# A change to a kernel

A Trainium2 kernel in raw Bass. Each change is traced through the code before it is run; then its result is given, and at the end why.

## The inputs

From the reference program:

~~~python
kernel_name = 'mk_seq_preln_d1_jaxref_r4_826e3a'
_drawn_inputs = setup_inputs
def setup_inputs(seed: int=0):
    np.random.seed(seed)
    _w = jnp.asarray
    def _L0_attn_setup():
        import jax, jax.numpy as jnp
        import numpy as np
        import math
        B, N, E, D = (4, 2048, 256, 64)
        key = jax.random.key(seed)
        kx, kq, kk, kv, ko = jax.random.split(key, 5)
        x = jax.random.normal(kx, (B, N, E), dtype=jnp.float32)
        wq = jnp.sign(jax.random.normal(kq, (D, E), dtype=jnp.float32)) / math.sqrt(E)
        wk = jnp.sign(jax.random.normal(kk, (D, E), dtype=jnp.float32)) / math.sqrt(E)
        wv = jnp.sign(jax.random.normal(kv, (D, E), dtype=jnp.float32)) / math.sqrt(E)
        wo = jnp.sign(jax.random.normal(ko, (E, D), dtype=jnp.float32)) / math.sqrt(D)
        return {'x': x, 'wq': wq, 'wk': wk, 'wv': wv, 'wo': wo}
    _L0_attn_in = _L0_attn_setup()
    def _L0_ffn_setup():
        import jax, jax.numpy as jnp
        import numpy as np
        import math
        BETA = 0.9
        THRESHOLD = 1.0
        NUM_STEPS = 5
        ALPHA = 2.0
        @jax.custom_vjp
        def spike_fn(u):
            return (u > 0).astype(u.dtype)
        def _spike_fwd(u):
            return (spike_fn(u), u)
        def _spike_bwd(u, g):
            s = jnp.pi / 2.0 * ALPHA * u
            return (g * (ALPHA / 2.0) / (1.0 + s * s),)
        spike_fn.defvjp(_spike_fwd, _spike_bwd)
        key = jax.random.key(seed)
        k1, k2, k3 = jax.random.split(key, 3)
        n_embd = 256
        x = jax.random.normal(k1, (4, 512, n_embd), dtype=jnp.float32)
        W_fc = jax.random.normal(k2, (4 * n_embd, n_embd), dtype=jnp.float32) / math.sqrt(n_embd)
        W_proj = jax.random.normal(k3, (n_embd, 4 * n_embd), dtype=jnp.float32) / math.sqrt(4 * n_embd)
        return {'x': x, 'W_fc': W_fc, 'W_proj': W_proj}
    _L0_ffn_in = _L0_ffn_setup()
    _d = {'L0_attn_x': _L0_attn_in['x'], 'L0_attn_wq': _L0_attn_in['wq'], 'L0_attn_wk': _L0_attn_in['wk'], 'L0_attn_wv': _L0_attn_in['wv'], 'L0_attn_wo': _L0_attn_in['wo'], 'L0_ffn_W_fc': _L0_ffn_in['W_fc'], 'L0_ffn_W_proj': _L0_ffn_in['W_proj']}
    _x0 = _d['L0_attn_x']
    _d['L0_attn_x'] = jax.random.normal(jax.random.fold_in(jax.random.key(seed), 1), (8, 1024, 256), dtype=_x0.dtype)
    del _x0
    return _d
def setup_inputs(seed=0):
    import zlib
    import numpy as np
    out = dict(_drawn_inputs(seed))
    spreads = {}
    factors = {}
    for name, (base, spread) in spreads.items():
        noise = np.random.default_rng([zlib.crc32(name.encode()), seed]).standard_normal(out[name].shape)
        drawn = base * np.exp(spread * noise) if base else spread * noise
        out[name] = jnp.asarray(drawn.astype(out[name].dtype))
    for name, factor in factors.items():
        out[name] = (out[name] * factor).astype(out[name].dtype)
    return out
~~~

## The kernel

This version passes the check below. Parts that the changes do not touch are left out, as marked.

~~~python
import concourse.bass as bass
from concourse import mybir
from contextlib import ExitStack
import math
import numpy as np
BATCHES, SEQ, EMB, HEAD, HID = 8, 1024, 256, 64, 1024
P = 128
GROUP = 512
TILES = GROUP // P
GROUPS = BATCHES * SEQ // GROUP
PER_BATCH = SEQ // GROUP
EC = EMB // P
FC = HID // P
GE = TILES * EMB
RING = 4
EPS = 1e-5
ATT_SCALE = math.sqrt(3.0 / HEAD)
BETA, THRESHOLD, NUM_STEPS = 0.9, 1.0, 5
UNROLL = 4
# ... lines 20 to 22 left out
def spike_counts(y):
    y, one = np.float32(y), np.float32(1.0)
    mem, count = np.float32(0.0), 0
    for _ in range(NUM_STEPS):
        reset = one if mem > np.float32(THRESHOLD) else np.float32(0.0)
        mem = np.float32(np.float32(np.float32(BETA) * mem) + y) - reset * np.float32(THRESHOLD)
        count += int(mem > np.float32(THRESHOLD))
    return count
def spike_thresholds():
    found = []
    for n in range(1, NUM_STEPS + 1):
        low, high = (int(np.float32(v).view(np.int32)) for v in (0.01, 4.0))
        while high - low > 1:
            mid = (low + high) // 2
            if spike_counts(np.int32(mid).view(np.float32)) >= n:
                high = mid
            else:
# ... lines 40 to 50 stand in the diff
            return ctx.enter_context(nc.sbuf_tensor(name, shape, dt))
        def bank(name):
            return ctx.enter_context(nc.psum_tensor(name, [P, 512], f32))
        def sem(name):
            return ctx.enter_context(nc.semaphore(name))
        wkv_raw = sb("wkv_raw", [P, EC * 2 * HEAD])
        wqq_raw = sb("wqq_raw", [P, EC * 2 * HEAD])
        wo2 = sb("wo2", [P, EMB])
        wkv_h, wkv_l = (sb(f"wkv_{s}", [P, EC, 2 * HEAD], f32r) for s in "hl")
        wqq_h, wqq_l = (sb(f"wqq_{s}", [P, EC, 2 * HEAD], f32r) for s in "hl")
# ... lines 61 to 74 stand in the diff
        eo_h, eo_l = (sb(f"eo_{s}", [P, EMB], f32r) for s in "hl")
        relu = sb("relu", [P, 2, GROUP])
        hid = sb("hid", [P, 4, GROUP])
        hid_h, hid_l = (sb(f"hid_{s}", [P, 2, FC, GROUP], f32r) for s in "hl")
        wup_raw = hid[:, :, :].rearrange("p s n -> p (s n)")
        wdn_raw = x1[:, 2:4, :].rearrange("p s n -> p (s n)")
        cnt = sb("cnt", [P, 2, 2, EMB])
        credit = sb("credit", [P, 1 + RING + 2])
# ... lines 83 to 97 stand in the diff
            return {0: work_ps[1], 2: y_ps[1]}.get(n, work_ps[0]) if isinstance(r, int) else work_ps[0]
        def kv_bank(r, n):
# ... lines 100 to 109 stand in the diff
        wdn_high, wdn_ready = sem("wdn_high"), sem("wdn_ready")
        stats_done = [sem(f"stats{n}_done") for n in (1, 2)]
# ... lines 112 to 123 stand in the diff
        att_done, x1_ready = sem("att_done"), sem("x1_ready")
        up_done, relu_done, hid_done = sem("up_done"), sem("relu_done"), sem("hid_done")
        hid_high, hid_ready = sem("hid_high"), sem("hid_ready")
        y_done, count_step, out_ready = sem("y_done"), sem("count_step"), sem("out_ready")
        last_y_done, last_step = sem("last_y_done"), sem("last_step")
        y_free = sem("y_free")
        def counted(r, first, per_round):
            assert first > 0 or isinstance(r, int), first
            return r * per_round + first
        def upto(r, n, per=1, plus=0):
            return counted(r, per * n + plus, per * UNROLL)
        def upto_batches(r, n):
# ... lines 136 to 141 stand in the diff
            with eng.Fori(0, LOOPS) as r:
                for j in range(UNROLL):
                    step(r, FIRST + j)
            for i in range(LAST, GROUPS + 1):
                step(0, i)
        def there(r, n):
            return not isinstance(r, int) or 0 <= n < GROUPS
        def is_first(r, i):
            return isinstance(r, int) and i == 0
        def is_last(r, n):
            return isinstance(r, int) and n == GROUPS - 1
        def lane(r, n, which):
            return 1 if isinstance(r, int) and n == 1 else which
# ... lines 155 to 157 left out
        @block.sync
        def _(sp):
            def load(r, n):
# ... lines 161 to 166 stand in the diff
            def store_last(first, end):
                sp.wait_ge(last_step, end * (NUM_STEPS + 1))
                n, cols = GROUPS - 1, slice(first * EMB, end * EMB)
                sp.dma_start(out_d[n, :, cols], x1[:, n % RING, cols]).then_inc(x1_free[n % RING], 16)
# ... lines 171 to 189 stand in the diff
            with sp.Fori(0, loops) as r:
                for j in range(UNROLL):
                    step(r, FIRST + j)
            for i in range(FIRST + UNROLL * loops, GROUPS):
# ... lines 194 to 197 left out
            for n, s in enumerate(x1_free):
                sp.wait_ge(s, 16 * (GROUPS // RING + 1 + 2 * (n == (GROUPS - 1) % RING)))
# ... lines 200 to 205 stand in the diff
                                    pattern=[[-1, P]], channel_multiplier=1).then_inc(ident_ready, 1)
            pool.wait_ge(half_ready, 1)
# ... lines 208 to 220 stand in the diff
                                        ALU.subtract).then_inc(hid_ready, 1)
            def step(r, i):
                for c in range(FC):
                    if c == 1 and there(r, i + 3):
                        inverse_deviation(r, i + 3, 0)
                    if c == 4 and there(r, i + 1):
# ... lines 227 to 233 stand in the diff
            low_half_of_weights(wdn_high, wdn_raw, wdn_h, wdn_l, wdn_ready, 0)
            low_half_of_weights(wdn_high, wdn_raw, wdn_h, wdn_l, wdn_ready, 1)
            inverse_deviation(0, 2, 0)
            inverse_deviation(0, 0, 1)
# ... lines 238 to 245 stand in the diff
                chunks = slice(h * high.shape[1] // 2, (h + 1) * high.shape[1] // 2)
                nc.scalar.activation(high[:, chunks, :], raw.rearrange("p (k n) -> p k n", k=high.shape[1])[:, chunks, :],
                                     ACT.Copy).then_inc(out_high, 1)
            def rectify(r, i, c):
# ... lines 250 to 252 left out
                nc.scalar.activation(relu[:, c % 2, :], hid_ps[c % 2][:, :], ACT.Relu).then_inc(relu_done, 1)
# ... lines 254 to 258 left out
            def high_half(r, i, c):
                act.wait_ge(hid_done, upto(r, i, FC, c + 1))
                nc.scalar.activation(hid_h[:, i % 2, c, :], hid[:, c % 4, :], ACT.Copy).then_inc(hid_high, 1)
            def kvT_out(r, n):
                act.wait_ge(kvT_done, upto(r, n + 1))
                if there(r, n - 1):
# ... lines 265 to 274 stand in the diff
                act.wait_ge(q_done, upto(r, n + 1))
                if there(r, n - 2):
                    act.wait_ge(att_done, upto(r, n - 1))
                nc.scalar.activation(qT[:, n % 2, :], q_bank(r, n)[:, :], ACT.Copy).then_inc(q_high, 1)
            def energy_first_half(r, n):
# ... lines 280 to 282 left out
                nc.scalar.activation(energy_half[:, :], e_ps[:, 0:HEAD], ACT.Copy, scale=ATT_SCALE)\
                    .then_inc(energy_out, 1)
            def eo_high_half(r, n):
                act.wait_ge(eo_done, upto_batches(r, n + 1))
# ... lines 287 to 301 stand in the diff
                    nc.scalar.activation(x2T_h[:, n % 2, k, :], turn2_banks(r, n)[k][:, :], ACT.Copy).then_inc(x2T_high, 1)
            def first_step():
                for c in range(FC):
                    rectify(0, 0, c)
                    if c:
# ... lines 307 to 320 stand in the diff
                high_half(0, 0, FC - 1)
                kv_high_half(0, 3)
            def step(r, i):
                if is_first(r, i):
                    first_step()
                    return
                for c in range(FC):
# ... lines 328 to 334 left out
                    if there(r, i + 2) and closes_batch(i + 2):
                        if c == 1:
                            energy_first_half(r, i + 2)
# ... lines 338 to 344 stand in the diff
                        x2T_high_half(r, i + 1)
                if there(r, i):
# ... lines 347 to 357 stand in the diff
            kvT_out(0, 1)
            kv_high_half(0, 1)
            half_of_columns(w_loaded["up"], wup_raw, wup_h, wup_high, 1)
            energy_first_half(0, PER_BATCH - 1)
            q_high_half(0, 1)
            eo_high_half(0, PER_BATCH - 1)
            half_of_columns(w_loaded["down"], wdn_raw, wdn_h, wdn_high, 0)
            half_of_columns(w_loaded["down"], wdn_raw, wdn_h, wdn_high, 1)
            x2T_high_half(0, 0)
            steps(act, step)
        @block.vector
        def _(dve):
            def as_f32(half):
                return half.bitcast(f32)
            nc.vector.memset(credit[:, 0:1], 0.0).then_inc(y_free, 2)
            for n, s in enumerate(x1_free):
                nc.vector.memset(credit[:, 1 + n:2 + n], 0.0).then_inc(s, 16)
            def low_half_of_weights(out_high, raw, high, low, ready):
# ... lines 376 to 393 stand in the diff
                    last = nc.vector.bn_stats(stat[b][:, t, :], (xs, x1)[which][:, n % RING, t * EMB:(t + 1) * EMB])
                last.then_inc(stats_done[which], 1)
                dve.wait_ge(stats_done[which], upto(r, n + 1))
                nc.vector.memset(credit[:, 1 + RING + which:2 + RING + which], 0.0)
                for t in range(TILES):
                    last = nc.vector.bn_aggr(mv[b][:, t, :], stat[b][:, t, :])
                last.then_inc(aggregated[which], 1)
# ... lines 401 to 435 stand in the diff
                    last = nc.vector.tensor_tensor(x2T_l[:, n % 2, k, :], turn2_banks(r, n)[k][:, :],
                                                   as_f32(x2T_h[:, n % 2, k, :]), ALU.subtract)
                last.then_inc(x2T_ready, 1)
            def q_low_half(r, n):
                dve.wait_ge(q_high, upto(r, n + 1))
                nc.vector.tensor_tensor(qT[HEAD:P, n % 2, :], q_bank(r, n)[HEAD:P, :],
                                        as_f32(qT[HEAD:P, n % 2, :]), ALU.subtract).then_inc(q_ready, 1)
            def energy_sum(r, n):
# ... lines 444 to 446 left out
                for twice in range(2):
                    last = nc.vector.scalar_tensor_tensor(energy[:, twice, :], e_ps[:, HEAD:P], ATT_SCALE,
                                                          energy_half[:, :], ALU.mult, ALU.add)
                last.then_inc(energy_ready, 1)
# ... lines 451 to 456 left out
            def spikes(r, n, pair, ops):
                for o in ops:
# ... lines 459 to 461 left out
                    cols = slice((2 * pair + a) * EMB, (2 * pair + a + 1) * EMB)
# ... lines 463 to 479 left out
            def last_spikes(t):
                cols = slice(t * EMB, (t + 1) * EMB)
# ... lines 482 to 484 left out
                dve.wait_ge(out_ready, 2 * (GROUPS - 1))
                nc.vector.tensor_scalar(acc, y, THETA[0], None, ALU.is_gt).then_inc(last_step, 1)
                for level in range(1, NUM_STEPS):
                    dve.wait_ge(last_step, t * (NUM_STEPS + 1) + level)
                    nc.vector.scalar_tensor_tensor(acc, y, THETA[level], acc, ALU.is_gt, ALU.add)\
                        .then_inc(last_step, 1)
                dve.wait_ge(last_step, t * (NUM_STEPS + 1) + NUM_STEPS)
                nc.vector.scalar_tensor_tensor(mine, acc, 1.0 / NUM_STEPS, mine, ALU.mult, ALU.add)\
                    .then_inc(last_step, 1)
            def first_moments(r, n):
                if isinstance(r, int) and n == 0:
                    dve.wait_ge(first_pair_loaded, 16)
                else:
# ... lines 498 to 514 stand in the diff
                    first_step()
                    return
                if there(r, i + 3):
                    first_moments(r, i + 3)
                if there(r, i + 2):
# ... lines 520 to 534 stand in the diff
                    return
# ... lines 536 to 568 stand in the diff
        def _(pe):
            mm = nc.tensor.matmul
            pe.wait_ge(ident_ready, 1)
            def three(dst, a, b, start, stop):
                mm(dst, a[0], b[0], start=start, stop=False)
                mm(dst, a[0], b[1], start=False, stop=False)
                return mm(dst, a[1], b[0], start=False, stop=stop)
            def keep_warm(rounds, idle=y_ps[1]):
# ... lines 577 to 615 stand in the diff
                for t in range(TILES):
                    cols = slice(t * P, (t + 1) * P)
                    last = nc.tensor.transpose(kv_bank(r, n)[:, cols], kvT[:, cols], ident[:, :])
# ... lines 619 to 631 stand in the diff
                if not closes_batch(n):
                    if there(r, n - PER_BATCH):
                        pe.wait_ge(eo_ready, upto_batches(r, n))
                for t in range(TILES):
                    flat = [kv[:, t, s, :, :].rearrange("p h d -> p (h d)") for s in range(2)]
                    last = mm(e_ps[:, 0:P], flat[1], flat[0], start=(t == 0 and not closes_batch(n)),
                              stop=(t == TILES - 1 and closes_batch(n)))
                last.then_inc(energy_done, 1)
            def energy_times_wo(r, n):
                pe.wait_ge(energy_ready, upto_batches(r, n + 1))
                if isinstance(r, int) and n == PER_BATCH - 1:
                    pe.wait_ge(w_loaded["o"], 16)
                mm(e_ps[:, 0:EMB], energy[:, :, :].rearrange("p t d -> p (t d)"), wo2[:, :],
                   start=True, stop=True).then_inc(eo_done, 1)
            def attend(r, n):
                pe.wait_ge(eo_ready, upto_batches(r, n + PER_BATCH))
                pe.wait_ge(q_ready, upto(r, n + 2 if there(r, n + 1) and not (isinstance(r, int) and n == 1) else n + 1))
                for t in range(TILES):
# ... lines 650 to 652 left out
                    last = mm(dst, q, eo_l[:, :], start=False, stop=True)
                last.then_inc(att_done, 1)
            def project_up(r, i, c):
                if c == 0:
                    pe.wait_ge(x2T_ready, upto(r, i + 1))
# ... lines 658 to 661 left out
                for k in range(EC):
                    cols = slice(c * P, (c + 1) * P)
                    last = three(hid_ps[c % 2][:, :], (wup_h[:, k, cols], wup_l[:, k, cols]),
                                 (x2T_h[:, i % 2, k, :], x2T_l[:, i % 2, k, :]), k == 0, k == EC - 1)
                last.then_inc(up_done, 1)
            def project_down(r, n, c):
# ... lines 668 to 675 left out
                cols = slice(t * P, (t + 1) * P)
                for f in range(half * FC // 2, (half + 1) * FC // 2):
                    last = three(dst, (hid_h[:, n % 2, f, cols], hid_l[:, n % 2, f, cols]),
                                 (wdn_h[:, f, :], wdn_l[:, f, :]), f == 0, f == FC - 1)
                if c % 4 == 3:
                    last.then_inc(y_done, 1)
            def last_project_down(t, halves):
                cols = slice(t * P, (t + 1) * P)
                for half in halves:
                    pe.wait_ge(hid_ready, (GROUPS - 1) * FC + (half + 1) * FC // 2)
                    for f in range(half * FC // 2, (half + 1) * FC // 2):
                        last = three(last_banks[t][:, 0:EMB], (hid_h[:, (GROUPS - 1) % 2, f, cols],
                                                               hid_l[:, (GROUPS - 1) % 2, f, cols]),
                                     (wdn_h[:, f, :], wdn_l[:, f, :]), f == 0, f == FC - 1)
                if 1 in halves:
                    last.then_inc(last_y_done, 1)
# ... lines 692 to 699 stand in the diff
                        project_kv(0, 2)
                    if c == 3:
# ... lines 702 to 708 stand in the diff
                        turn_second(0, 1)
                    if c == 7:
                        turn_kv(0, 3)
            def step(r, i):
                if is_first(r, i):
# ... lines 714 to 723 left out
                for c in range(FC):
# ... lines 725 to 728 left out
                    if c == 0 and there(r, i + 2):
                        project_q(r, i + 2)
                    if c == 1 and there(r, i + 2):
                        energy_sum(r, i + 2)
                    if c == 2 and there(r, i + 2) and closes_batch(i + 2):
# ... lines 734 to 766 stand in the diff
    from concourse.bass_utils import run_bass_kernel_spmd
    def chunks(w):
        rows, n = w.shape
        return np.ascontiguousarray(w.reshape(rows // P, P, n).transpose(1, 0, 2).reshape(P, -1))
    x, wq, wk, wv, wo, w_fc, w_proj = (np.asarray(a) for a in (
# ... lines 772 to 777 stand in the diff
        "w_up": chunks(w_fc.T),
        "w_down": chunks(w_proj.T),
# ... lines 780 to 783 left out
    out = nc.dram_tensor("out_dram", (BATCHES * SEQ, EMB), mybir.dt.float32, kind="ExternalOutput").ap()
    build(nc, *args, out)
    r = run_bass_kernel_spmd(nc, [{f"{n}_dram": a for n, a in arrays.items()}], core_ids=[0])
    return r.results[0]["out_dram"].reshape(BATCHES, SEQ, EMB)
~~~

## The check

Each version is built for the chip and then run in the instruction-level simulator with its race detector on. The run must end, and the outputs must be finite and agree with the reference within bounds. A version can fail by a data race, a semaphore race, a deadlock, NaN or inf, wrong values, a read of memory that it has not written, or a refusal by the build. The simulator fills memory that was never written with NaN and refuses most reads of bytes that still belong to an earlier tile. The race detector takes semaphore waits and drains, with what follows from them, as order. Queue order serves between TensorE's matmuls and transposes, except in the row-tile case below; on another engine it does not order a compute instruction's write after an earlier compute instruction's read, whatever the distance. It also counts as data races, when nothing orders them, two engines on one PSUM bank and 32-partition quadrant, reads included; two matmuls from different row tiles of one tiling mode into one bank and quadrant; and two Pool instructions in which different Q7 cores both read or both write the same 16 partitions, the cores being counted from each operand's start partition. A wait on an engine's compute instruction covers its earlier compute instructions. Most reads of SBUF or PSUM bytes last written under another tensor's name are refused, padding included.

## Change 1, to the kernel above

~~~diff
--- before.py
+++ after.py
@@ -40,11 +40,12 @@
                 low = mid
         found.append(float(np.int32(low).view(np.float32)))
     return found
-def build(nc, x, w_kv, w_qq, w_o, w_up, w_down, out):
+def build(nc, x, x_turned, w_kv, w_qq, w_o, w_up, w_down, out):
     f32, f32r = mybir.dt.float32, mybir.dt.float32r
     ACT, ALU = mybir.ActivationFunctionType, mybir.AluOpType
     THETA = spike_thresholds()
     x_d = x.rearrange("(g p t) e -> g p (t e)", p=P, t=TILES)
+    xT_d = x_turned.rearrange("(g p) n -> g p n", p=P)
     out_d = out.rearrange("(g p t) e -> g p (t e)", p=P, t=TILES)
     with ExitStack() as ctx:
         def sb(name, shape, dt=f32):
@@ -61,14 +62,16 @@
         wup_h, wup_l = (sb(f"wup_{s}", [P, EC, HID], f32r) for s in "hl")
         wdn_h, wdn_l = (sb(f"wdn_{s}", [P, FC, EMB], f32r) for s in "hl")
         ident = sb("ident", [P, P])
+        averager = sb("averager", [P, P])
         xs = sb("xs", [P, RING, GE])
         x1 = sb("x1", [P, RING, GE])
-        xn = sb("xn", [P, GE])
         x2n = sb("x2n", [P, GE])
-        xnT_h, xnT_l = (sb(f"xnT_{s}", [P, 2, EC, GROUP], f32r) for s in "hl")
+        xT_h, xT_l = (sb(f"xT_{s}", [P, 2, EC, GROUP], f32r) for s in "hl")
         x2T_h, x2T_l = (sb(f"x2T_{s}", [P, 2, EC, GROUP], f32r) for s in "hl")
         qT = sb("qT", [P, 2, GROUP], f32r)
         kvT = sb("kvT", [P, GROUP])
+        kv_scaled = sb("kv_scaled", [P, GROUP])
+        xT_raw = sb("xT_raw", [P, EC, GROUP])
         kv = sb("kv", [P, TILES, 2, 2, HEAD], f32r)
         energy_half = sb("energy_half", [P, HEAD])
         energy = sb("energy", [P, 2, HEAD])
@@ -83,15 +86,18 @@
         stat = [sb(f"stat{n}", [P, TILES, 6]) for n in (1, 2)]
         mv = [sb(f"mv{n}", [P, TILES, 2]) for n in (1, 2)]
         ve = [sb(f"ve{n}", [P, TILES]) for n in (1, 2)]
-        rstd = [sb(f"rstd{n}", [P, TILES]) for n in (1, 2)]
+        rstd1 = sb("rstd1", [P, RING, TILES])
+        rstd2 = sb("rstd2", [P, TILES])
         neg_half = sb("neg_half", [P, TILES])
         hid_ps = [bank(f"hid_ps{n}") for n in range(2)]
         y_ps = [bank(f"y_ps{n}") for n in range(2)]
         work_ps = [bank(f"work_ps{n}") for n in range(2)]
         kv_ps = bank("kv_ps")
         e_ps = bank("e_ps")
-        def turn_banks(r, n):
-            return {1: hid_ps, 2: y_ps}.get(n, work_ps) if isinstance(r, int) else work_ps
+        def turned(r, n):
+            if isinstance(r, int) and n == 1:
+                return x2n[:, :].rearrange("p (k n) -> p k n", k=EC)
+            return xT_raw[:, :, :]
         def turn2_banks(r, n):
             return {0: y_ps}.get(n, work_ps) if isinstance(r, int) else work_ps
         def q_bank(r, n):
@@ -100,10 +106,13 @@
             return {1: y_ps[0]}.get(n, kv_ps) if isinstance(r, int) else kv_ps
         last_banks = work_ps + hid_ps
         first_pair_loaded = sem("first_pair_loaded")
+        xT_loaded = [sem(f"xT_loaded{n}") for n in range(2)]
         x_loaded = [sem(f"x_loaded{n}") for n in range(RING)]
         x1_free = [sem(f"x1_free{n}") for n in range(RING)]
         w_loaded = {n: sem(f"w_loaded_{n}") for n in ("kv", "qq", "o", "up", "down")}
         ident_zero, ident_ready, half_ready = sem("ident_zero"), sem("ident_ready"), sem("half_ready")
+        averager_ready, mean_done = sem("averager_ready"), sem("mean_done")
+        wkv_centred, wqq_centred = sem("wkv_centred"), sem("wqq_centred")
         wkv_high, wkv_ready = sem("wkv_high"), sem("wkv_ready")
         wqq_high, wqq_ready = sem("wqq_high"), sem("wqq_ready")
         wup_high, wup_ready = sem("wup_high"), sem("wup_ready")
@@ -112,12 +121,11 @@
         moments_ready = [sem(f"moments{n}_ready") for n in (1, 2)]
         aggregated = [sem(f"moments{n}_aggregated") for n in (1, 2)]
         rstd_ready = [sem(f"rstd{n}_ready") for n in (1, 2)]
-        norm_ready = [sem("xn_ready"), sem("x2n_ready")]
-        norm_turned = [sem("xn_turned"), sem("x2n_turned")]
-        xnT_high, xnT_ready = sem("xnT_high"), sem("xnT_ready")
+        x2n_ready, x2n_turned = sem("x2n_ready"), sem("x2n_turned")
+        xT_high, xT_ready = sem("xT_high"), sem("xT_ready")
         x2T_high, x2T_ready = sem("x2T_high"), sem("x2T_ready")
         kvT_done, kvT_ready = sem("kvT_done"), sem("kvT_ready")
-        kv_turned, kv_high, kv_ready = sem("kv_turned"), sem("kv_high"), sem("kv_ready")
+        kv_turned, kv_in_scale, kv_high, kv_ready = sem("kv_turned"), sem("kv_in_scale"), sem("kv_high"), sem("kv_ready")
         q_done, q_high, q_ready = sem("q_done"), sem("q_high"), sem("q_ready")
         energy_done, energy_out, energy_ready = sem("energy_done"), sem("energy_out"), sem("energy_ready")
         eo_done, eo_high, eo_ready = sem("eo_done"), sem("eo_high"), sem("eo_ready")
@@ -136,6 +144,8 @@
             return counted(r, n // PER_BATCH, UNROLL // PER_BATCH)
         def upto_slot(r, n):
             return counted(r, 16 * (n // RING + 1), 16 * UNROLL // RING)
+        def upto_pair(r, n):
+            return counted(r, 16 * (n // 2 + 1), 16 * UNROLL // 2)
         def steps(eng, step):
             for i in range(0, FIRST):
                 step(0, i)
@@ -161,6 +171,11 @@
                 if there(r, n - RING):
                     sp.wait_ge(x1_ready, upto(r, n - RING + 1))
                 sp.dma_start(xs[:, n % RING, :], x_d[r * UNROLL + n, :, :]).then_inc(x_loaded[n % RING], 16)
+            def load_turned(r, n):
+                if there(r, n - 2):
+                    sp.wait_ge(xT_ready, upto(r, n) if not isinstance(r, int) or n > 2 else 1)
+                sp.dma_start(turned(r, n).rearrange("p k n -> p (k n)"), xT_d[r * UNROLL + n, :, :])\
+                    .then_inc(xT_loaded[n % 2], 16)
             def store(r, n):
                 sp.wait_ge(out_ready, upto(r, n + 1, 2))
                 sp.dma_start(out_d[r * UNROLL + n, :, :], x1[:, n % RING, :]).then_inc(x1_free[n % RING], 16)
@@ -171,19 +186,25 @@
             def step(r, i):
                 if there(r, i + RING + 1):
                     load(r, i + RING + 1)
+                if there(r, i + RING) and not (isinstance(r, int) and i < 0):
+                    load_turned(r, i + RING)
                 if there(r, i - 1):
                     store(r, i - 1)
+            sp.dma_start(wkv_raw[:, :], w_kv).then_inc(w_loaded["kv"], 16)
+            load_turned(0, 0)
+            sp.dma_start(wqq_raw[:, :], w_qq).then_inc(w_loaded["qq"], 16)
             for pair, loaded in enumerate((first_pair_loaded, x_loaded[0])):
                 cols = slice(pair * GE // 2, (pair + 1) * GE // 2)
                 sp.dma_start(xs[:, 0, cols], x_d[0, :, cols]).then_inc(loaded, 16)
+            load_turned(0, 1)
             load(0, 1)
-            sp.dma_start(wkv_raw[:, :], w_kv).then_inc(w_loaded["kv"], 16)
-            sp.dma_start(wqq_raw[:, :], w_qq).then_inc(w_loaded["qq"], 16)
             sp.dma_start(wup_raw, w_up).then_inc(w_loaded["up"], 16)
             sp.dma_start(wdn_raw, w_down).then_inc(w_loaded["down"], 16)
             sp.dma_start(wo2[:, :], w_o).then_inc(w_loaded["o"], 16)
             load(0, 2)
+            load_turned(0, 2)
             load(0, 3)
+            load_turned(0, 3)
             for i in range(-1, FIRST):
                 step(0, i)
             loops = (GROUPS - RING - 1 - FIRST) // UNROLL
@@ -200,6 +221,7 @@
         @block.gpsimd
         def _(pool):
             nc.gpsimd.memset(ident[:, :], 0.0).then_inc(ident_zero, 1)
+            nc.gpsimd.memset(averager[:, :], 1.0 / EMB).then_inc(averager_ready, 1)
             nc.gpsimd.memset(neg_half[:, :], -0.5).then_inc(half_ready, 1)
             pool.wait_ge(ident_zero, 1)
             nc.gpsimd.affine_select(out=ident[:, :], in_=ident[:, :], compare_op=ALU.not_equal, fill=1.0, base=0,
@@ -208,13 +230,20 @@
             def inverse_deviation(r, n, which):
                 pool.wait_ge(moments_ready[which], upto(r, n + 1))
                 b = lane(r, n, which)
-                nc.gpsimd.tensor_tensor(rstd[b][:, :], ve[b][:, :], neg_half[:, :], ALU.pow)\
+                power = rstd2[:, :] if which else rstd1[:, n % RING, :]
+                nc.gpsimd.tensor_tensor(power, ve[b][:, :], neg_half[:, :], ALU.pow)\
                     .then_inc(rstd_ready[which], 1)
             def low_half_of_weights(out_high, raw, high, low, ready, h):
                 pool.wait_ge(out_high, h + 1)
                 chunks = slice(h * high.shape[1] // 2, (h + 1) * high.shape[1] // 2)
                 nc.gpsimd.tensor_tensor(low[:, chunks, :], raw.rearrange("p (k n) -> p k n", k=low.shape[1])[:, chunks, :],
                                         high[:, chunks, :].bitcast(f32), ALU.subtract).then_inc(ready, 1)
+            def xT_low_half(r, n):
+                for k in range(EC):
+                    pool.wait_ge(xT_high, upto(r, n, EC, k + 1))
+                    last = nc.gpsimd.tensor_tensor(xT_l[:, n % 2, k, :], turned(r, n)[:, k, :],
+                                                   xT_h[:, n % 2, k, :].bitcast(f32), ALU.subtract)
+                last.then_inc(xT_ready, 1)
             def low_half(r, i, c):
                 pool.wait_ge(hid_high, upto(r, i, FC, c + 1))
                 nc.gpsimd.tensor_tensor(hid_l[:, i % 2, c, :], hid[:, c % 4, :], hid_h[:, i % 2, c, :].bitcast(f32),
@@ -227,7 +256,9 @@
                         inverse_deviation(r, i + 1, 1)
                     if there(r, i):
                         low_half(r, i, c)
+            xT_low_half(0, 0)
             inverse_deviation(0, 0, 0)
+            xT_low_half(0, 1)
             inverse_deviation(0, 1, 0)
             low_half_of_weights(wup_high, wup_raw, wup_h, wup_l, wup_ready, 0)
             low_half_of_weights(wup_high, wup_raw, wup_h, wup_l, wup_ready, 1)
@@ -238,8 +269,8 @@
             steps(pool, step)
         @block.scalar
         def _(act):
-            def high_half_of_weights(loaded, raw, high, out_high):
-                act.wait_ge(loaded, 16)
+            def high_half_of_weights(centred, raw, high, out_high):
+                act.wait_ge(centred, 1)
                 nc.scalar.activation(high[:, :, :], raw, ACT.Copy).then_inc(out_high, 1)
             def half_of_columns(loaded, raw, high, out_high, h):
                 act.wait_ge(loaded, 16)
@@ -265,10 +296,10 @@
                     act.wait_ge(kv_turned, upto(r, n))
                 nc.scalar.activation(kvT[:, :], kv_bank(r, n)[:, :], ACT.Copy).then_inc(kvT_ready, 1)
             def kv_high_half(r, n):
-                act.wait_ge(kv_turned, upto(r, n + 1))
+                act.wait_ge(kv_in_scale, upto(r, n + 1))
                 if there(r, n - 1):
                     act.wait_ge(energy_done, upto(r, n))
-                src = kv_bank(r, n)[:, :].rearrange("p (a d) -> p a d", d=HEAD)
+                src = kv_scaled[:, :].rearrange("p (a d) -> p a d", d=HEAD)
                 dst = kv[:, :, :, 0, :].rearrange("p t s d -> p (t s) d")
                 nc.scalar.activation(dst, src, ACT.Copy).then_inc(kv_high, 1)
             def q_high_half(r, n):
@@ -287,15 +318,15 @@
                 if there(r, n - 2):
                     act.wait_ge(att_done, upto(r, n - 1))
                 nc.scalar.activation(eo_h[:, :], e_ps[:, 0:EMB], ACT.Copy).then_inc(eo_high, 1)
-            def xnT_high_half(r, n):
-                act.wait_ge(norm_turned[0], upto(r, n + 1))
+            def xT_high_half(r, n):
+                act.wait_ge(xT_loaded[n % 2], upto_pair(r, n))
                 if there(r, n - 2):
                     act.wait_ge(q_done, upto(r, n - 1))
-                    act.wait_ge(kvT_done, upto(r, n - 1))
                 for k in range(EC):
-                    nc.scalar.activation(xnT_h[:, n % 2, k, :], turn_banks(r, n)[k][:, :], ACT.Copy).then_inc(xnT_high, 1)
+                    nc.scalar.activation(xT_h[:, n % 2, k, :], turned(r, n)[:, k, :], ACT.Copy)\
+                        .then_inc(xT_high, 1)
             def x2T_high_half(r, n):
-                act.wait_ge(norm_turned[1], upto(r, n + 1))
+                act.wait_ge(x2n_turned, upto(r, n + 1))
                 if there(r, n - 2):
                     act.wait_ge(up_done, upto(r, n - 1, FC))
                 for k in range(EC):
@@ -307,14 +338,14 @@
                         high_half(0, 0, c - 1)
                     square(0, 0, c)
                     if c == 0:
-                        xnT_high_half(0, 2)
+                        xT_high_half(0, 2)
                     if c == 2:
                         kvT_out(0, 2)
                     if c == 3:
                         q_high_half(0, 2)
                     if c == 4:
                         kv_high_half(0, 2)
-                        xnT_high_half(0, 3)
+                        xT_high_half(0, 3)
                     if c == 6:
                         kvT_out(0, 3)
                         x2T_high_half(0, 1)
@@ -338,7 +369,7 @@
                         if c == 2:
                             eo_high_half(r, i + 2)
                     if c == 4 and there(r, i + 3):
-                        xnT_high_half(r, i + 3)
+                        xT_high_half(r, i + 3)
                     if c == 6 and there(r, i + 3):
                         kvT_out(r, i + 3)
                     if c == 6 and there(r, i + 1):
@@ -347,11 +378,11 @@
                     high_half(r, i, FC - 1)
                 if there(r, i + 3):
                     kv_high_half(r, i + 3)
-            high_half_of_weights(w_loaded["kv"], wkv_raw[:, :], wkv_h, wkv_high)
-            high_half_of_weights(w_loaded["qq"], wqq_raw[:, :], wqq_h, wqq_high)
-            xnT_high_half(0, 0)
+            xT_high_half(0, 0)
+            high_half_of_weights(wkv_centred, wkv_raw[:, :], wkv_h, wkv_high)
+            high_half_of_weights(wqq_centred, wqq_raw[:, :], wqq_h, wqq_high)
+            xT_high_half(0, 1)
             kvT_out(0, 0)
-            xnT_high_half(0, 1)
             kv_high_half(0, 0)
             half_of_columns(w_loaded["up"], wup_raw, wup_h, wup_high, 0)
             q_high_half(0, 0)
@@ -376,18 +407,35 @@
                 dve.wait_ge(out_high, 1)
                 nc.vector.tensor_tensor(low[:, :, :], raw.rearrange("p (k n) -> p k n", k=low.shape[1]),
                                         as_f32(high[:, :, :]), ALU.subtract).then_inc(ready, 1)
+            def centre_weights(loaded, raw, first, centred):
+                dve.wait_ge(loaded, 16)
+                dve.wait_ge(mean_done, first + 1)
+                w = raw.rearrange("p (k n) -> p k n", k=EC)
+                mean = hid_ps[first][:, 0:2 * HEAD].unsqueeze(1).broadcast_to([P, EC, 2 * HEAD])
+                nc.vector.tensor_tensor(w, w, mean, ALU.subtract).then_inc(centred, 1)
+            def kv_scale(r, n):
+                dve.wait_ge(kv_turned, upto(r, n + 1))
+                dve.wait_ge(rstd_ready[0], upto(r, n + 1))
+                if there(r, n - 1):
+                    dve.wait_ge(kv_ready, upto(r, n))
+                by_token = rstd1[:, n % RING, :].unsqueeze(2).broadcast_to([P, TILES, 2 * HEAD])
+                nc.vector.tensor_tensor(kv_scaled[:, :].rearrange("p (t d) -> p t d", t=TILES),
+                                        kv_bank(r, n)[:, :].rearrange("p (t d) -> p t d", t=TILES),
+                                        by_token, ALU.mult).then_inc(kv_in_scale, 1)
             def kv_low_half(r, n):
                 dve.wait_ge(kv_high, upto(r, n + 1))
-                src = kv_bank(r, n)[:, :].rearrange("p (a d) -> p a d", d=HEAD)
+                src = kv_scaled[:, :].rearrange("p (a d) -> p a d", d=HEAD)
                 high = kv[:, :, :, 0, :].rearrange("p t s d -> p (t s) d")
                 low = kv[:, :, :, 1, :].rearrange("p t s d -> p (t s) d")
                 nc.vector.tensor_tensor(low, src, as_f32(high), ALU.subtract).then_inc(kv_ready, 1)
             def moments(r, n, which):
                 b = lane(r, n, which)
                 if there(r, n - 1) and b == which:
-                    dve.wait_ge(norm_ready[which], upto(r, n, 2))
+                    dve.wait_ge(rstd_ready[which], upto(r, n))
+                    if which:
+                        dve.wait_ge(x2n_ready, upto(r, n, 2))
                 if isinstance(r, int) and which == 1 and n == 0:
-                    dve.wait_ge(norm_ready[0], 4)
+                    dve.wait_ge(rstd_ready[0], 2)
                 for t in range(TILES):
                     if t == TILES // 2 and isinstance(r, int) and n == 0 and which == 0:
                         dve.wait_ge(x_loaded[0], 16)
@@ -401,35 +449,34 @@
                 dve.wait_ge(aggregated[which], upto(r, n + 1))
                 nc.vector.tensor_scalar(ve[b][:, :], mv[b][:, :, 1], EPS, None, ALU.add)\
                     .then_inc(moments_ready[which], 1)
-            def normalise(r, n, which):
-                b = lane(r, n, which)
-                dve.wait_ge(rstd_ready[which], upto(r, n + 1))
-                if there(r, n - 1) and b == which:
-                    dve.wait_ge(norm_turned[which], upto(r, n))
-                if isinstance(r, int) and which == 1 and n == 0:
-                    dve.wait_ge(norm_turned[0], 2)
+            def normalise(r, n):
+                dve.wait_ge(rstd_ready[1], upto(r, n + 1))
+                if there(r, n - 1):
+                    dve.wait_ge(x2n_turned, upto(r, n))
+                else:
+                    dve.wait_ge(xT_ready, 2)
                 for t in range(TILES):
                     cols = slice(t * EMB, (t + 1) * EMB)
-                    last = nc.vector.tensor_scalar((xn, x2n)[b][:, cols], (xs, x1)[which][:, n % RING, cols],
-                                                   mv[b][:, t, 0:1], rstd[b][:, t:t + 1],
-                                                   ALU.subtract, ALU.mult)
+                    last = nc.vector.tensor_scalar(x2n[:, cols], x1[:, n % RING, cols], mv[1][:, t, 0:1],
+                                                   rstd2[:, t:t + 1], ALU.subtract, ALU.mult)
                     if t % 2:
-                        last.then_inc(norm_ready[which], 1)
+                        last.then_inc(x2n_ready, 1)
             def residual(r, n):
                 dve.wait_ge(att_done, upto(r, n + 1))
                 dve.wait_ge(x1_free[n % RING], upto_slot(r, n))
-                for k in range(2):
-                    cols = slice(k * 512, (k + 1) * 512)
-                    last = nc.vector.tensor_tensor(x1[:, n % RING, cols], work_ps[k][:, :], xs[:, n % RING, cols],
-                                                   ALU.add)
+                for t in range(TILES):
+                    cols = slice(t * EMB, (t + 1) * EMB)
+                    att = work_ps[t // 2][:, (t % 2) * EMB:(t % 2 + 1) * EMB]
+                    last = nc.vector.scalar_tensor_tensor(x1[:, n % RING, cols], att, rstd1[:, n % RING, t:t + 1],
+                                                          xs[:, n % RING, cols], ALU.mult, ALU.add)
                 last.then_inc(x1_ready, 1)
                 dve.wait_ge(x1_ready, upto(r, n + 1))
-            def xnT_low_half(r, n):
+            def xT_low_half(r, n):
                 for k in range(EC):
-                    dve.wait_ge(xnT_high, upto(r, n, EC, k + 1))
-                    last = nc.vector.tensor_tensor(xnT_l[:, n % 2, k, :], turn_banks(r, n)[k][:, :],
-                                                   as_f32(xnT_h[:, n % 2, k, :]), ALU.subtract)
-                last.then_inc(xnT_ready, 1)
+                    dve.wait_ge(xT_high, upto(r, n, EC, k + 1))
+                    last = nc.vector.tensor_tensor(xT_l[:, n % 2, k, :], turned(r, n)[:, k, :],
+                                                   as_f32(xT_h[:, n % 2, k, :]), ALU.subtract)
+                last.then_inc(xT_ready, 1)
             def x2T_low_half(r, n):
                 for k in range(EC):
                     dve.wait_ge(x2T_high, upto(r, n, EC, k + 1))
@@ -498,17 +545,18 @@
                     dve.wait_ge(x_loaded[n % RING], upto_slot(r, n))
                 moments(r, n, 0)
             def first_step():
-                normalise(0, 2, 0)
-                xnT_low_half(0, 2)
-                first_moments(0, 3)
+                xT_low_half(0, 2)
                 residual(0, 1)
                 moments(0, 1, 1)
+                first_moments(0, 2)
+                normalise(0, 1)
+                q_low_half(0, 2)
+                kv_scale(0, 2)
                 kv_low_half(0, 2)
-                normalise(0, 3, 0)
-                q_low_half(0, 2)
-                normalise(0, 1, 1)
-                xnT_low_half(0, 3)
                 x2T_low_half(0, 1)
+                xT_low_half(0, 3)
+                first_moments(0, 3)
+                kv_scale(0, 3)
                 kv_low_half(0, 3)
             def step(r, i):
                 if is_first(r, i):
@@ -520,15 +568,13 @@
                     q_low_half(r, i + 2)
                 if there(r, i + 2) and closes_batch(i + 2):
                     energy_sum(r, i + 2)
-                if there(r, i + 3):
-                    normalise(r, i + 3, 0)
                 if there(r, i + 2) and closes_batch(i + 2):
                     eo_low_half(r, i + 2)
                 if there(r, i + 1):
                     residual(r, i + 1)
                     moments(r, i + 1, 1)
                 if there(r, i + 3):
-                    xnT_low_half(r, i + 3)
+                    xT_low_half(r, i + 3)
                 if is_last(r, i - 1):
                     for t in range(TILES):
                         last_spikes(t)
@@ -536,33 +582,33 @@
                 if there(r, i - 1):
                     spikes(r, i - 1, 0, range(0, PAIR_OPS // 2))
                 if there(r, i + 1):
-                    normalise(r, i + 1, 1)
+                    normalise(r, i + 1)
                 if there(r, i - 1):
                     spikes(r, i - 1, 0, range(PAIR_OPS // 2, PAIR_OPS))
                 if there(r, i + 1):
                     x2T_low_half(r, i + 1)
                 if there(r, i + 3):
+                    kv_scale(r, i + 3)
                     kv_low_half(r, i + 3)
                 if there(r, i - 1):
                     spikes(r, i - 1, 1, range(PAIR_OPS))
+            centre_weights(w_loaded["kv"], wkv_raw[:, :], 0, wkv_centred)
             first_moments(0, 0)
-            normalise(0, 0, 0)
+            low_half_of_weights(wkv_high, wkv_raw[:, :], wkv_h, wkv_l, wkv_ready)
+            centre_weights(w_loaded["qq"], wqq_raw[:, :], 1, wqq_centred)
+            low_half_of_weights(wqq_high, wqq_raw[:, :], wqq_h, wqq_l, wqq_ready)
             first_moments(0, 1)
-            low_half_of_weights(wkv_high, wkv_raw[:, :], wkv_h, wkv_l, wkv_ready)
-            xnT_low_half(0, 0)
-            normalise(0, 1, 0)
-            low_half_of_weights(wqq_high, wqq_raw[:, :], wqq_h, wqq_l, wqq_ready)
-            xnT_low_half(0, 1)
+            kv_scale(0, 0)
             kv_low_half(0, 0)
             q_low_half(0, 0)
+            kv_scale(0, 1)
             kv_low_half(0, 1)
             energy_sum(0, PER_BATCH - 1)
             q_low_half(0, 1)
             eo_low_half(0, PER_BATCH - 1)
-            first_moments(0, 2)
             residual(0, 0)
             moments(0, 0, 1)
-            normalise(0, 0, 1)
+            normalise(0, 0)
             x2T_low_half(0, 0)
             steps(dve, step)
         @block.tensor
@@ -577,39 +623,30 @@
                 with pe.Fori(0, rounds) as _:
                     for _ in range(UNROLL):
                         nc.tensor.transpose(idle[:, 0:P], ident[:, :], ident[:, :])
-            def turn_first(r, n):
-                if isinstance(r, int) and n == 2:
-                    pe.wait_ge(x2T_ready, 1)
-                if n >= 3 or not isinstance(r, int):
-                    pe.wait_ge(x1_ready, upto(r, n - 1))
+            def average_weights(loaded, raw, first):
+                pe.wait_ge(loaded, 16)
+                for k in range(EC):
+                    last = mm(hid_ps[first][:, 0:2 * HEAD], averager[:, :], raw[:, k * 2 * HEAD:(k + 1) * 2 * HEAD],
+                              start=(k == 0), stop=(k == EC - 1))
+                last.then_inc(mean_done, 1)
+            def turn_second(r, n):
                 for t in range(TILES):
                     if t % 2 == 0:
-                        pe.wait_ge(norm_ready[0], upto(r, n, 2, t // 2 + 1))
-                    for k in range(EC):
-                        at = t * EMB + k * P
-                        last = nc.tensor.transpose(turn_banks(r, n)[k][:, t * P:(t + 1) * P],
-                                                   (xn, x2n)[lane(r, n, 0)][:, at:at + P], ident[:, :])
-                last.then_inc(norm_turned[0], 1)
-            def turn_second(r, n):
-                if there(r, n + 2) and turn2_banks(r, n) is work_ps:
-                    pe.wait_ge(xnT_ready, upto(r, n + 3))
-                for t in range(TILES):
-                    if t % 2 == 0:
-                        pe.wait_ge(norm_ready[1], upto(r, n, 2, t // 2 + 1))
+                        pe.wait_ge(x2n_ready, upto(r, n, 2, t // 2 + 1))
                     for k in range(EC):
                         at = t * EMB + k * P
                         last = nc.tensor.transpose(turn2_banks(r, n)[k][:, t * P:(t + 1) * P], x2n[:, at:at + P],
                                                    ident[:, :])
-                last.then_inc(norm_turned[1], 1)
+                last.then_inc(x2n_turned, 1)
             def project_kv(r, n):
-                pe.wait_ge(xnT_ready, upto(r, n + 1))
+                pe.wait_ge(xT_ready, upto(r, n + 1))
                 if there(r, n - 2):
                     pe.wait_ge(kv_ready, upto(r, n))
                 if isinstance(r, int) and n == 0:
                     pe.wait_ge(wkv_ready, 1)
                 for k in range(EC):
                     last = three(kv_bank(r, n)[:, :], (wkv_h[:, k, :], wkv_l[:, k, :]),
-                                 (xnT_h[:, n % 2, k, :], xnT_l[:, n % 2, k, :]), k == 0, k == EC - 1)
+                                 (xT_h[:, n % 2, k, :], xT_l[:, n % 2, k, :]), k == 0, k == EC - 1)
                 last.then_inc(kvT_done, 1)
             def turn_kv(r, n):
                 pe.wait_ge(kvT_ready, upto(r, n + 1))
@@ -619,13 +656,13 @@
                 last.then_inc(kv_turned, 1)
             def project_q(r, n):
                 if isinstance(r, int) and n < 3:
-                    pe.wait_ge(xnT_ready, n + 1)
+                    pe.wait_ge(xT_ready, n + 1)
                     pe.wait_ge(wqq_ready, 1)
                 else:
                     pe.wait_ge(x2T_ready, upto(r, n - 1))
                 for k in range(EC):
                     last = three(q_bank(r, n)[:, :], (wqq_h[:, k, :], wqq_l[:, k, :]),
-                                 (xnT_h[:, n % 2, k, :], xnT_l[:, n % 2, k, :]), k == 0, k == EC - 1)
+                                 (xT_h[:, n % 2, k, :], xT_l[:, n % 2, k, :]), k == 0, k == EC - 1)
                 last.then_inc(q_done, 1)
             def energy_sum(r, n):
                 pe.wait_ge(kv_ready, upto(r, n + 1))
@@ -692,8 +729,6 @@
             def first_step():
                 for c in range(FC):
                     project_up(0, 0, c)
-                    if c == 0:
-                        turn_first(0, 2)
                     if c == 1:
                         attend(0, 1)
                     if c == 2:
@@ -702,7 +737,6 @@
                         project_q(0, 2)
                     if c == 4:
                         turn_kv(0, 2)
-                        turn_first(0, 3)
                     if c == 6:
                         energy_sum(0, 2)
                         project_kv(0, 3)
@@ -734,33 +768,32 @@
                         energy_times_wo(r, i + 2)
                     if c == 3 and there(r, i + 1):
                         attend(r, i + 1)
-                    if c == 4 and there(r, i + 3):
-                        turn_first(r, i + 3)
                     if c == 6 and there(r, i + 3):
                         project_kv(r, i + 3)
                     if c == 6 and there(r, i + 1):
                         turn_second(r, i + 1)
                     if c == 7 and there(r, i + 3):
                         turn_kv(r, i + 3)
-            keep_warm(9)
-            turn_first(0, 0)
-            keep_warm(2)
+            keep_warm(4)
+            pe.wait_ge(averager_ready, 1)
+            average_weights(w_loaded["kv"], wkv_raw, 0)
+            average_weights(w_loaded["qq"], wqq_raw, 1)
+            keep_warm(4)
             project_kv(0, 0)
-            turn_first(0, 1)
+            project_q(0, 0)
             turn_kv(0, 0)
-            project_q(0, 0)
             project_kv(0, 1)
+            project_q(0, 1)
+            turn_kv(0, 1)
             energy_sum(0, 0)
-            turn_kv(0, 1)
-            project_q(0, 1)
             energy_sum(0, 1)
-            keep_warm(2)
+            keep_warm(4)
             energy_times_wo(0, PER_BATCH - 1)
             keep_warm(2)
             attend(0, 0)
-            keep_warm(8)
+            keep_warm(16)
             turn_second(0, 0)
-            keep_warm(2, work_ps[1])
+            keep_warm(4, work_ps[1])
             steps(pe, step)
 def kernel(L0_attn_x, L0_attn_wq, L0_attn_wk, L0_attn_wv, L0_attn_wo, L0_ffn_W_fc, L0_ffn_W_proj):
     import concourse.bacc as bacc
@@ -772,6 +805,7 @@
         L0_attn_x, L0_attn_wq, L0_attn_wk, L0_attn_wv, L0_attn_wo, L0_ffn_W_fc, L0_ffn_W_proj))
     arrays = {
         "x": np.ascontiguousarray(x.reshape(-1, EMB)),
+        "x_turned": np.ascontiguousarray(x.reshape(GROUPS, P, TILES, EC, P).transpose(0, 4, 3, 2, 1).reshape(GROUPS * P, -1)),
         "w_kv": chunks(np.concatenate([wk.T, wv.T], axis=1)),
         "w_qq": chunks(np.concatenate([wq.T, wq.T], axis=1)),
         "w_o": np.concatenate([wo.T, wo.T], axis=0),
~~~

### Trace

1. Hunks in order.
- `build` gains `x_turned`, with the view `xT_d`.
- SBUF: adds `averager`, `kv_scaled`, `xT_raw`; drops `xn`; renames `xnT_*` to `xT_*`.
- `rstd1` gets RING slots and `rstd2` stands alone. `turn_banks` becomes `turned` (SBUF).
- Semaphores: adds `xT_loaded`, `averager_ready`, `mean_done`, `w*_centred`, `kv_in_scale`; renames others.
- SP: `load_turned`, new load order.
- Pool: averager memset, ringed `rstd1`, `xT_low_half` for groups 0 and 1.
- ACT: reads centred weights, `turned`, `kv_scaled`.
- DVE: `centre_weights`, `kv_scale`, scaled `residual`; first normalisation gone; `first_moments(0, 2)` leaves the prologue for `first_step`, and `first_moments(0, 3)` moves later in it.
- PE: `average_weights` added; `turn_first` and a wait in `turn_second` removed.
- Host: `x_turned` array.

2. Layout and arithmetic. `transpose(0, 4, 3, 2, 1)` of [g, p, t, k, e] gives [g, e, k, t, p], so column t*128+p of chunk k is token (p, t). After `turn_kv`, partition p and columns t*128.. hold that token, and `rstd1[p, slot, t]` scales it. Subtracting the column mean of W equals subtracting the mean of x. The averager product sums 2 chunks of 128 rows times 1/256, which is the mean on every partition. Attention is linear in q, so scaling by `rstd1` in `residual` is right.

3. Space, bytes per partition.
- Raw weights and `wo2`: 3072; kv/qq halves: 4096; up and down halves: 32768; `ident` and `averager`: 1024. Sum 40960.
- `xs` and `x1`: 32768; `x2n`: 4096; `xT` and `x2T`: 32768. Sum 110592.
- `qT`: 4096; `kvT` and `kv_scaled`: 4096; `xT_raw`: 4096; `kv`: 4096; energies: 768. Sum 127744.
- `eo`: 2048; `relu`: 4096; `hid`: 8192; hid halves: 65536; `cnt`: 4096. Sum 211712.
- Small statistics come to about 412, so about 212124. The Trainium skill's SBUF page gives about 208 KiB usable, 212992. It fits narrowly, small paddings included.

4. Weight centring. PE waits `averager_ready`, writes `hid_ps[0]` and increments `mean_done`, then does the same in `hid_ps[1]`. DVE waits `first + 1`, so PE's read of `wkv_raw` is over before the in-place write, and the two engines are then on different banks. ACT waits for `centred`. A VectorE operand pair of one SBUF and one PSUM tensor is legal by the skill's PSUM page. PE's later `project_up(0, 0, 0)` into `hid_ps[0]` waits for `x2T_ready`, far behind these reads. Closed.

5. Turned loads. Group 0 goes to `xT_raw`, group 1 to `x2n`, group 2 to `xT_raw` after `xT_ready >= 1`, group 3 after `xT_ready >= 3`, and a middle group 8 after 8. Each previous reader is the low half that raises that count, itself behind ACT's `xT_high`. `xT_loaded[n % 2]` receives 16 for n=0 and 16 more for n=2 only after group 0 landed. `normalise(0, 0)` overwrites `x2n` only after `xT_ready >= 2`. Can Pool's and DVE's increments of `xT_ready` mix? DVE first increments it in `first_step`, behind that same wait for 2, so they cannot.

6. Buffer reuse with waits removed. `xT_high_half` drops `kvT_done`; PE issues `project_kv(n-2)` before `project_q(n-2)` for 0, 1, 2 and later, so `q_done` covers both. `turn_second(1)` writes `work_ps` after `x2n_ready >= 3`, behind `residual(0, 1)` on DVE. `project_q(0, 3)` waits only for `x2T_ready >= 2`, now issued ahead of `xT_low_half(0, 3)`; the earlier PE `project_kv(0, 3)` waits for `xT_ready >= 4`, which closes it.

7. Statistics lanes. `moments(0, 1, 0)` uses lane 1. `moments(0, 0, 1)` waits `rstd_ready[0] >= 2`, so Pool has read `ve[1]`. `moments(0, 2, 0)` waits for the same 2. No overwrite appears here.

8. Does Pool's queue still match the moved DVE calls? Pool's prologue after the diff is `xT_low_half(0, 0)`, `inverse_deviation(0, 0, 0)`, `xT_low_half(0, 1)`, `inverse_deviation(0, 1, 0)`, the up and down low halves, then the unchanged lines:
`inverse_deviation(0, 2, 0)`
`inverse_deviation(0, 0, 1)`.
The first runs `pool.wait_ge(moments_ready[which], upto(r, n + 1))`, that is `moments_ready[0] >= 3`.

9. Increments of `moments_ready[0]` come from `moments(..., 0)` alone, one per group. The DVE prologue now calls `first_moments(0, 0)` and `first_moments(0, 1)`, so the value is 2. `residual(0, 0)` and `moments(0, 0, 1)` follow; the latter raises `moments_ready[1]`. Then `normalise(0, 0)` runs `dve.wait_ge(rstd_ready[1], upto(r, n + 1))`, needing 1.

10. The only source of `rstd_ready[1]` = 1 is Pool's `inverse_deviation(0, 0, 1)`, which sits behind the wait for `moments_ready[0] >= 3`. The third increment is in `first_moments(0, 2)`, now inside `first_step`, which DVE reaches only through `steps(dve, step)`, after `normalise(0, 0)`. Each engine's stream passes its waits in program order, so Pool waits for DVE and DVE for Pool. The old order had `first_moments(0, 2)` ahead of `residual(0, 0)`, which supplied the 3.

11. Could either wait be met another way? `rstd_ready[0]` is another semaphore, and no DMA or ACT instruction increments `moments_ready`. The left-out lines 20 to 22 cannot alter these prologue calls. Can DVE reach `normalise(0, 0)` at all? Its earlier waits need only Pool's first entries, PE and ACT prologue work and loads, all issued ahead of any Pool stop; if it did not reach it, that would also be a hang.

12. The same shape recurs in step 0. Pool's c == 1 waits for `moments_ready[0] >= 4` ahead of `inverse_deviation(0, 1, 1)` at c == 4, while DVE's `normalise(0, 1)` precedes `first_moments(0, 3)`. That is a second cycle behind the first.

13. Weighing. No race or unwritten read was found in the prologue, and the space fits. The cycle of steps 8 to 10 holds on every schedule: Pool stops at `moments_ready[0] >= 3` and DVE at `rstd_ready[1] >= 1`, and PE, ACT and SP run dry behind them. The forecast is a deadlock.

Verdict before the run: it deadlocks (chance of passing: 2 in 100).

### Result

The version deadlocked.

~~~text
DeadlockException: Deadlock detected!
simulate(): machine quiescent with 37 timeline(s) still parked — deadlock:
  core 0 I-1342: parked on SemWait { wait: SyncWait { sync_type: semaphore, id: 138, ant_name: Some("rstd2_ready"), wait_mode: sem_ge_imm, wait_value: Some(1), wait_reg: None }, receive_overhead_ns: 11 }
  core 0 I-236: parked on SemWait { wait: SyncWait { sync_type: semaphore, id: 133, ant_name: Some("moments1_ready"), wait_mode: sem_ge_imm, wait_value: Some(3), wait_reg: None }, receive_overhead_ns: 35 }
  core 0 I-2470: parked on SemWait { wait: SyncWait { sync_type: semaphore, id: 139, ant_name: Some("x2n_ready"), wait_mode: sem_ge_imm, wait_value: Some(1), wait_reg: None }, receive_overhead_ns: 29 }
[cut]
~~~

## Trying a fix

Steps 8 to 10 found it: `moments1_ready` needs 3 on Pool, `rstd2_ready` needs 1 on DVE. Step 12's cycle follows. A third: `x2T_low_half(0, 1)` needs `turn_second(0, 1)`, behind `project_kv(0, 3)`, which needs the later `xT_low_half(0, 3)`. DVE's order must match Pool's and PE's.

~~~diff
--- before.py
+++ after.py
@@ -547,14 +547,13 @@
             def first_step():
                 xT_low_half(0, 2)
+                first_moments(0, 3)
                 residual(0, 1)
                 moments(0, 1, 1)
-                first_moments(0, 2)
                 normalise(0, 1)
                 q_low_half(0, 2)
                 kv_scale(0, 2)
                 kv_low_half(0, 2)
+                xT_low_half(0, 3)
                 x2T_low_half(0, 1)
-                xT_low_half(0, 3)
-                first_moments(0, 3)
                 kv_scale(0, 3)
                 kv_low_half(0, 3)
@@ -607,4 +606,5 @@
             q_low_half(0, 1)
             eo_low_half(0, PER_BATCH - 1)
+            first_moments(0, 2)
             residual(0, 0)
             moments(0, 0, 1)
~~~

Pool gets its third and fourth `moments_ready[0]` before DVE needs the second-norm deviations, and PE gets `xT_ready` 4 before DVE waits for `x2T_high`. The loads of groups 2 and 3 into `xs` do not wait for the moved calls. No count or byte changes. `project_q(0, 3)` is now also covered by `x2T_ready`. The remaining risk is a race or a wrong value in the steps after the prologue, which the deadlock hid; the left-out waits bear on it. Chance of passing: 83 in 100.

The patched version passed the check.

The run bears out that no cycle is left in the simulator and that the outputs agree with the reference; it was not run on a chip. The patch cures the fault. It gives up the later places of `first_moments(0, 2)`, `first_moments(0, 3)` and `xT_low_half(0, 3)`, and keeps the turned loads, the centring and the scaling. The three moves, in two hunks, ran together, so none is proven alone, and the second and third cycles never showed in a message.

## Why change 1 failed

The deciding rule comes from the code: each stream meets its waits in program order, so two streams stop for good when the increment that each needs lies behind the other's wait. The same holds for a ring of more than two streams, as in the third cycle, which runs through DVE, ACT and PE. In the original passing kernel `xnT_low_half(0, 3)` likewise stood ahead of `x2T_low_half(0, 1)`. The failing version would hang on a chip too (not run); the Trainium skill's "Debugging Trainium Hangs" lists unsatisfiable semaphore waits as a cause.

The trace in hindsight. The forecast of a deadlock was right, and steps 8 to 10 decided it. The recounted SBUF total is 212124 bytes against about 208 KiB. Step 12's second cycle is real in the code but was not reached, since the first stops the kernel. Step 6 named the wait of `project_kv(0, 3)` for `xT_ready >= 4` and the new place of `xT_low_half(0, 3)`, but used them only to rule out a race. It did not ask whether DVE reaches that call, which is where the third cycle lies. The deadlock by itself did not settle the layout or reuse claims of steps 2 to 7; the pass of the patched version supports them, except that it no longer has the order of `x2T_low_half(0, 1)` ahead of `xT_low_half(0, 3)` that step 6 treats.

To carry over. When a change moves a producing call later in one engine's stream, recount that semaphore at each fixed wait in the other engines' streams, and check that no increment the producer's engine needs first, directly or through other engines, is queued behind such a wait.
